# A change to a kernel

A Trainium2 kernel in Tile. Each change is traced through the code before it is run; then its result is given, and at the end why.

## The inputs

The reference program's inputs, by name, type and shape:

~~~text
x: float32 [625, 512]
src: int32 [20625]
dst: int32 [20625]
edge_type_4: int32 [20625]
edge_weight: float32 [20625]
L0_gnn_W_self: float32 [512, 512]
L0_gnn_b_self: float32 [512]
L0_gnn_W_rel: float32 [4, 512, 512]
L0_gnn_b_rel: float32 [4, 512]
L0_gnn_ln1_g: float32 [512]
L0_gnn_ln1_b: float32 [512]
L0_gnn_ln2_g: float32 [512]
L0_gnn_ln2_b: float32 [512]
L0_gnn_W_ffn1: float32 [512, 1024]
L0_gnn_b_ffn1: float32 [1024]
L0_gnn_W_ffn2: float32 [1024, 512]
L0_gnn_b_ffn2: float32 [512]
~~~

## The kernel

This version passes the check below. Parts that the changes do not touch are left out, as marked.

~~~python
from contextlib import ExitStack
import math
import concourse.bass as bass
import concourse.tile as tile
from concourse import mybir
from concourse.masks import make_identity
from concourse._compat import with_exitstack
F32 = mybir.dt.float32
F32R = mybir.dt.float32r
I32 = mybir.dt.int32
BF16 = mybir.dt.bfloat16
AF = mybir.ActivationFunctionType
ALU = mybir.AluOpType
P = 128
EG = 3
# ... lines 16 to 22 stand in the diff
        def edge_of(node, sign):
            q = min(node, n_nodes) / n_nodes
            return node * per_node + sign * (4.0 * math.sqrt(n_free * q * (1.0 - q)) + 1.0)
        self.window = []
        for j in range(n_tiles):
            lo = max((n for n in range(n_nodes) if edge_of(n, 1) <= j * P), default=0)
            hi = min((n for n in range(n_nodes) if edge_of(n, -1) > j * P + P - 1), default=n_nodes)
            self.window.append((lo, hi))
        self.gap = nb * P - n_nodes
        self.gap_at = 2 * P - 1
        self.first = [b * P - (self.gap if b > 1 else 0) for b in range(nb)]
        self.rows = [(self.gap - 1 if b == 2 else 0, P - (b == 1)) for b in range(nb)]
        inner = [j for j in range(n_tiles) if set(self.blocks_of(j)) <= set(range(1, nb - 1))]
        self.group0, self.groups = inner[0], len(inner) // EG
        for j in range(self.group0, self.group0 + EG * self.groups, EG):
            self.window[j:j + EG] = [(self.window[j][0], self.window[j + EG - 1][1])] * EG
        self.s1, self.s8 = round(P / per_node), round(8 * P / per_node)
        starts = [self.s8 * (j // 8) + self.s1 * (j % 8) for j in range(n_tiles)]
        self.base = min(w[0] - s for w, s in zip(self.window, starts))
        self.width = max(w[1] - s for w, s in zip(self.window, starts)) - self.base
        self.starts = [s + self.base for s in starts]
        self.blocks = [self.blocks_of(j) for j in range(n_tiles)]
        self.window = [(self.row(lo), self.row(hi - 1) + 1) for lo, hi in self.window]
    def blocks_of(self, j):
        lo, hi = self.window[j]
        return list(range(self.row(lo) // P, self.row(hi - 1) // P + 1))
    def row(self, node):
        return node + (self.gap if node >= self.gap_at else 0)
    def lines(self):
        outer = [(b, [j for j, bs in enumerate(self.blocks) if bs == [b]]) for b in (0, len(self.first) - 1)]
        return [(b, t[0], min(len(t), most)) for (b, t), most in zip(outer, LINES)]
ORDER = []
class Plan:
# ... lines 56 to 61 left out
    def op(self, engine, us, fn, after=(), take=(), give=(), lag=0.08, rank=None, order=False, level=None):
# ... lines 63 to 67 left out
        o.after = [(a, a.us if order and a.engine == engine else a.us + (0.0 if a.engine == engine == "PE" else a.lag))
                   for a in after if a is not None]
        o.n, o.at, o.nexts, o.buffers = len(self.ops), None, [], {}
        for a, _ in o.after:
# ... lines 72 to 82 left out
    def written(self):
        unused, done = {k: list(n) for k, n in self.tiles.items()}, set()
        for n in ORDER:
            o = self.ops[n]
            assert all(a in done for a, _ in o.after)
# ... lines 88 to 90 left out
            for k, of, at in ((*g, 0)[:3] for g in o.give if not isinstance(g, str)):
                unused[k].append(of.buffers[k][at] if isinstance(of, Plan.Op) else of)
# ... lines 93 to 95 left out
    def times(self):
        left, order, t = list(self.ops), [], 0.0
        free, buffers, back = {"POOL": 3.9, "DVE": 1.2}, dict(self.buffers), []
# ... lines 99 to 101 left out
        while left:
# ... lines 103 to 115 left out
            for o in can.values():
# ... lines 117 to 123 left out
                for k in o.give:
                    k, of, at = (k, None, 0) if isinstance(k, str) else (*k, 0)[:3]
                    back.append((t + o.us + o.lag, k, of.buffers[k][at] if isinstance(of, Plan.Op) else of))
# ... lines 127 to 129 left out
            if not can:
                times = [e[0] for e in back] + list(free.values())
                times += [max(a.at + d for a, d in o.after) for o in left
                          if o.after and all(a.at is not None for a, _ in o.after)]
# ... lines 134 to 136 left out
def gnn_layer(ctx, tc, x, edges, edge_line, edge_groups, w_self, w_rel, w_ffn1, w_ffn2, rows_in, bf_in, out, n_edges):
    nc = tc.nc
    N, D = out.shape
    R = w_rel.shape[0]
    F = w_ffn1.shape[2]
    NT = edges.shape[2]
    NB = -(-N // P)
    NP = NB * P
# ... lines 145 to 147 left out
    ep = EdgePlan(N, NT, n_edges - N, NB)
    plan = ep.blocks
    NC = R * NB
    HOTS = 8
    OUTER = (0, NB - 1)
    tiles_of = {b: [j for j in range(NT) if plan[j] == [b]] for b in OUTER}
# ... lines 154 to 157 left out
    const = ctx.enter_context(tc.tile_pool(name="const", bufs=1))
    work = ctx.enter_context(tc.tile_pool(name="work", bufs=2))
    dram = ctx.enter_context(tc.tile_pool(name="dram", bufs=1, space=bass.MemoryType.DRAM))
    ps = ctx.enter_context(tc.tile_pool(name="ps", bufs=1, space=bass.MemoryType.PSUM))
    ps_acc = ctx.enter_context(tc.tile_pool(name="ps_acc", bufs=1, space=bass.MemoryType.PSUM))
    ps_one = ctx.enter_context(tc.tile_pool(name="ps_one", bufs=1, space=bass.MemoryType.PSUM))
    ps_add = ctx.enter_context(tc.tile_pool(name="ps_add", bufs=1, space=bass.MemoryType.PSUM))
    mid = ctx.enter_context(tc.tile_pool(name="mid", bufs=1))
# ... lines 166 to 169 left out
        n = given.get(kind, 0)
        if laid_out and laid_out[0].now is not None and kind in laid_out[0].now:
            n = next(laid_out[0].now[kind])
        else:
            given[kind] = (n + 1) % len(own_buffers[kind])
        return own_buffers[kind][n]
    early_stack = ctx.enter_context(ExitStack())
    early = early_stack.enter_context(tc.tile_pool(name="early", bufs=1))
    xs = const.tile([P, NB, D], F32, name="xs")
    brel_bc = early.tile([P, R * D], F32, name="brel_bc")
    rows = const.tile([P, 5 * D], F32, name="rows")
    bf2_bc = early.tile([P, D], F32, name="bf2_bc")
    ed = const.tile([P, 4, NT], I32, name="ed")
    ws_sb = const.tile([P, KD, D], F32, name="ws_sb")
    bf = const.tile([P, KF + KD], F32, name="bf")
    bf1 = bf[:, :KF]
    w1_sb = const.tile([P, KD, F], F32, name="w1_sb")
    w2_sb = const.tile([P, KF, D], F32, name="w2_sb")
    def load_x(b0, b1):
        nc.sync.dma_start(xs[:, b0:b1, :], x[ep.first[b0]:ep.first[b0] + (b1 - b0) * P, :].rearrange("(b p) d -> p b d", p=P))
    def load_wr(r, ks=((0, KD),)):
        wr_sb.setdefault(r, None)
        if wr_sb[r] is None:
            wr_sb[r] = early.tile([P, KD, D], F32, tag="wr", name=f"wr_{r}", bufs=2)
        for k0, k1 in ks:
            nc.sync.dma_start(wr_sb[r][:, k0:k1, :],
                              w_rel[r, :, k0:k1, :])
    wr_sb = {}
    zeros = const.tile([P, D], BF16, name="zeros")
    nc.vector.memset(zeros, 0.0)
    lines = ep.lines()
    line, cells = [], []
# ... lines 202 to 212 stand in the diff
    def load_rows(to, n0, n1):
        nc.sync.dma_start(to, bass.AP(tensor=rows_in.tensor, offset=rows_in.offset + n0,
                                      ap=[[0, P], [1, n1 - n0]]))
    nc.scalar.dma_start(xs[:, 0, D // 2:], x[:P, D // 2:])
    nc.sync.dma_start(xs[:, 0, :D // 2], x[:P, :D // 2])
    load_wr(0, [(0, 1)])
# ... lines 219 to 230 stand in the diff
    load_rows(brel_bc[:, D:], D, R * D)
    load_rows(rows, R * D, (R + 5) * D)
    load_rows(bf2_bc, (R + 5) * D, (R + 6) * D)
    def later_loads(r):
        if r == 0:
            load_wr(2)
            clear_cells(1)
            nc.sync.dma_start(ws_sb, w_self)
            nc.sync.dma_start(bf, bf_in)
        if r == 1:
            load_wr(3)
            nc.sync.dma_start(w1_sb, w_ffn1)
        if r == 2:
            nc.sync.dma_start(w2_sb, w_ffn2)
    bself_bc, g1_bc, b1_bc, g2_bc, b2_bc = (
        rows[:, i * D:(i + 1) * D] for i in range(5))
    ident = const.tile([P, P], F32, name="ident")
    make_identity(nc, ident)
    ones = const.tile([P, 1], F32, name="ones")
    nc.vector.memset(ones, 1.0)
    gelu_of = const.tile([P, 1], F32, name="gelu_of")
    GROUP0, GROUPS = ep.group0, ep.groups
    INNER = NB - len(OUTER)
    xw = const.tile([P, 5, INNER], F32, name="xw")
    x_cols = const.tile([P, INNER, EG, 3], F32, name="x_cols")
    x_on = const.tile([P, INNER, EG - 1], F32, name="x_on")
    x_step = const.tile([P, INNER, EG], F32, name="x_step")
    x_row = const.tile([P, INNER], I32, name="x_row")
    x_one = const.tile([P, 4, INNER], F32, name="x_one")
    x_hots = const.tile([P, INNER, P], F32R, name="x_hots")
    x_group = const.tile([P, INNER], I32, name="x_group")
    x_edges = const.tile([P, INNER, EG, 4], I32, name="x_edges")
# ... lines 263 to 268 left out
    before = early.tile([P, P], F32, name="before")
    all_ones = early.tile([P, P], F32, name="all_ones")
    half = const.tile([P, 1], F32, name="half")
    nc.vector.memset(half, -0.5)
    node_row = const.tile([P, NP], F32, name="node_row")
    nc.gpsimd.iota(node_row, pattern=[[1, NP]], base=0, channel_multiplier=0,
# ... lines 275 to 291 left out
    def rsqrt_pow(t):
        v, y = t[:, 0:1], t[:, 1:2]
        nc.gpsimd.tensor_tensor(y, v, half, op=ALU.pow)
        return y
# ... lines 296 to 300 left out
    def transposed(dest, in_, name):
        n = dest.shape[1]
        nc.scalar.copy(dest, turn(in_, name, n)[:, :n, :])
    z = const.tile([P, NB, D], F32, name="z")
    own_buffers["T"] = [const.tile([P, KD, P + 1], F32, name=f"T_{b}") for b in range(NB)]
    hT = [t[:, :, :P] for t in own_buffers["T"]]
    rx = const.tile([P, NB, 3], F32, name="rx")
    def pre_norm(i, mean):
        for c in (slice(0, D // 2), slice(D // 2, D)) if i == 0 else (slice(0, D),):
            nc.vector.tensor_scalar(z[:, i, c], xs[:, i, c], mean, 0.0, op0=ALU.subtract, op1=ALU.max)
        nc.vector.tensor_scalar(rx[:, i, 0:1], var_of[i], EPS, None, op0=ALU.add)
        rsqrt_pow(rx[:, i, :])
    junk = ps_acc.tile([P, D], F32, tag="acc", name="junk")
    def centre_x(i):
        nc.scalar.activation(junk, xs[:, i, :], AF.Copy, accum_out=rx[:, i, 0:1])
        nc.scalar.activation(rx[:, i, 2:3], rx[:, i, 0:1], AF.Copy, scale=-1.0 / D)
        nc.scalar.activation(z[:, i, :], xs[:, i, :], AF.Relu, bias=rx[:, i, 2:3])
    def spread_x(i):
        nc.scalar.activation(junk, xs[:, i, :], AF.Square, bias=rx[:, i, 2:3], accum_out=rx[:, i, 0:1])
        nc.scalar.activation(rx[:, i, 0:1], rx[:, i, 0:1], AF.Copy, scale=1.0 / D, bias=EPS)
    var_of = {}
    def x_stats(i):
        st = work.tile([P, 2 if i == 0 else 1, 6], F32, tag="bn", name=f"st_x{i}", bufs=HOTS)
        w = D // st.shape[1]
        for h in range(st.shape[1]):
# ... lines 326 to 338 left out
    def table_rows(r, i, between=None):
        c = r * NB + i
        cuts = (0, 3 * D // 4, D) if c == NC - 1 else (0, D)
        at = [slice(*h) for h in zip(cuts, cuts[1:])]
        p = [buffer("ps") for h in at]
        for p_, h in zip(p, at):
# ... lines 345 to 359 left out
        for p_, h in zip(p, at):
            made_row.append(nc.vector.scalar_tensor_tensor(m[:, h], p_[:, :h.stop - h.start], rx[:, i, 1:2],
                                           brel_bc[:, r * D + h.start:r * D + h.stop], op0=ALU.mult, op1=ALU.add).ins)
            stored.append(nc.sync.dma_start(table[row0:row0 + P, h], m[:, h]).ins)
    begun = set()
    def accumulate(b, rows_, of, scale):
        halves = [h for h in range(rows_.start // (P // 2), rows_.stop // (P // 2))]
        of_kind = [[h for h in halves if ((b, h) in begun) == k] for k in (False, True)]
        for k, hs in enumerate(of_kind):
            if hs:
                at = slice(hs[0] * (P // 2), (hs[-1] + 1) * (P // 2))
                nc.vector.scalar_tensor_tensor(z[at, b, :], of[at, :], scale[at, :], z[at, b, :] if k else bself_bc[at, :],
                                               op0=ALU.mult, op1=ALU.add)
                begun.update((b, h) for h in hs)
    def self_part(i):
        p = []
        def half_of(k0):
            if k0 == 0:
                p.append(buffer("ps"))
            for k in range(k0, k0 + KD // 2):
                nc.tensor.matmul(p[0], hT[i][:, k, :], ws_sb[:, k, :],
                                 start=(k == 0), stop=(k == KD - 1))
        def added():
            accumulate(i, slice(0, P), p[0], rx[:, i, 1:2])
        return (lambda: half_of(0)), (lambda: half_of(KD // 2)), added
    fl = const.tile([P, 3, NT], F32, name="fl")
    src_f, dst_f, typ_f = fl[:, 0, :], fl[:, 1, :], fl[:, 2, :]
    wgt = ed[:, 3, :].bitcast(F32)
    row_i = const.tile([P, NT], I32, name="row_i")
    node_i = early.tile([P, 2, NT], I32, name="node_i")
    shift = early.tile([P, 2, NT], F32, name="shift")
    n_out = const.tile([1, 1], I32, name="n_out")
    lim = early.tile([P, 4, NT], F32, name="lim")
    limits = []
# ... lines 394 to 405 stand in the diff
        nc.vector.tensor_tensor(lim[:, 0, :], dst_f, lim[:, 0, :], op=ALU.is_lt)
        nc.vector.tensor_tensor(lim[:, 1, :], dst_f, lim[:, 1, :], op=ALU.is_ge)
        nc.vector.tensor_scalar(lim[:, 3, :], lim[:, 2, :], float(ep.width), None, op0=ALU.is_ge)
        nc.vector.tensor_scalar(lim[:, 2, :], lim[:, 2, :], 0.0, None, op0=ALU.is_lt)
        cnt = const.tile([P, 1], F32, name="cnt")
        nc.vector.reduce_sum(cnt, lim.rearrange("p a t -> p (a t)"), axis=mybir.AxisListType.X)
        def total():
            pcnt = buffer("ps")
            nc.tensor.matmul(pcnt[0:1, 0:1], cnt, ones, start=True, stop=False)
            nc.tensor.matmul(pcnt[0:1, 0:1], x_missing, ones, start=False, stop=False)
            for i in range(2 * len(lines)):
                nc.tensor.matmul(pcnt[0:1, 0:1], far[:, i:i + 1], ones, start=False, stop=(i == 2 * len(lines) - 1))
            return lambda: nc.vector.tensor_copy(n_out, pcnt[0:1, 0:1])
        return total
    banked_blocks = [(b, j0 + m, n - m) for (b, j0, n), (_, _, m) in zip(outer, lines) if n > m]
    NE = sum(n for _, _, n in banked_blocks)
    GW = D // NC
    scattered_to = max(window(lines[1][0], lines[1][1] + k)[1] for k in range(lines[1][2]))
    outer_tiles = [(b, j) for b, j0, n in banked_blocks for j in range(j0, j0 + n)]
    bank_of = []
    for b, j in outer_tiles:
        lo, hi = window(b, j)
        if not bank_of or bank_of[-1][0] != b or hi - bank_of[-1][1] > GW:
            bank_of.append([b, lo, hi])
        else:
            bank_of.append(bank_of[-1])
            bank_of[-1][2] = hi
    key = mid.tile([P, 3, NE], F32, name="key")
    sums_w = {}
    key_row = node_row[:, :GW * NC]
    w2 = mid.tile([P, 2, NE], F32R, name="w2")
    def outer_columns():
        ki = key[:, 0:2, :].bitcast(I32)
        nc.vector.tensor_copy(fl, ed[:, 0:3, :])
        nc.vector.tensor_scalar(shift, fl[:, 0:2, :], float(ep.gap_at), float(ep.gap), op0=ALU.is_ge, op1=ALU.mult)
# ... lines 441 to 443 left out
        for b, j0, n in banked_blocks:
            to, at = slice(k, k + n), slice(j0, j0 + n)
            nc.vector.tensor_scalar(ki[:, 0, to], node_i[:, 0, at], P - 1, None, op0=ALU.bitwise_and)
            nc.vector.tensor_scalar(ki[:, 1, to], node_i[:, 0, at], 7, None, op0=ALU.logical_shift_right)
            nc.vector.tensor_scalar(key[:, 2, to], lim[:, 0, at], float(b * P), None, op0=ALU.max)
# ... lines 449 to 454 left out
        for _, j0, n in banked_blocks:
            to, at = slice(k, k + n), slice(j0, j0 + n)
            nc.vector.scalar_tensor_tensor(key[:, 1, to], typ_f[:, at], float(NB), key[:, 1, to],
                                           op0=ALU.mult, op1=ALU.add)
            k += n
        nc.vector.scalar_tensor_tensor(key[:, 1, :], key[:, 2, :], float(NC), key[:, 1, :],
                                       op0=ALU.mult, op1=ALU.add)
    bank = {}
    def empty_bank(k):
        b, n0, n1 = bank_of[k]
        p, t = bank[b, n0], mid.tile([P, D], F32, tag="sum", name=f"sum_{b}_{n0}", bufs=SUM)
# ... lines 466 to 491 left out
    def node_hots(k0, n, box):
        box["oh"] = buffer("os")
        nc.vector.tensor_tensor(box["oh"][:, :n, :], key[:, 0, k0:k0 + n].unsqueeze(2).to_broadcast([P, n, P]),
                                node_row[:, :P].unsqueeze(1).to_broadcast([P, n, P]), op=ALU.is_equal)
# ... lines 496 to 506 left out
    def weighted_hots(k0, n, box):
        box["ohw"] = buffer("ohw")
        for k in range(k0, k0 + n):
            for part in range(2):
                nc.scalar.activation(box["ohw"][:, k - k0, part, :], box["oh"][:, k - k0, :], AF.Copy,
                                     scale=w2[:, part, k:k + 1].bitcast(F32))
# ... lines 513 to 526 left out
    for b, _, n in lines:
# ... lines 528 to 530 left out
        for of, name in ((place, "place"), (found, "found"), (weight, "weight")):
            of.append((mid if name == "weight" else early).tile([P, n], F32, name=f"{name}_{b}"))
        cell.append(mid.tile([P, n], I32, name=f"cell_{b}"))
        line_f.append(early.tile([P, 3, n + 2 * NEAR + 1], F32, name=f"line_f{b}"))
        line_key.append(early.tile([P, n + 2 * NEAR + 1], F32, name=f"line_key{b}"))
    def sliding(t, at, n, w):
        return bass.AP(tensor=t.tensor, offset=t.offset + at, ap=[list(t.ap[0]), [1, n], [1, w]])
    def line_columns(i, e):
        b, _, n = lines[i]
        own = slice(NEAR, NEAR + n)
        up = early.tile([P, 2, n + 2 * NEAR + 1], F32, tag="line_up", name=f"line_up{b}", bufs=1)
        nc.vector.tensor_copy(line_f[i], line[i][:, 0:3, :])
        nc.vector.tensor_scalar(up, line_f[i][:, 0:2, :], float(ep.gap_at), float(ep.gap), op0=ALU.is_ge, op1=ALU.mult)
        nc.vector.tensor_add(line_f[i][:, 0:2, :], line_f[i][:, 0:2, :], up)
        s, d, t = (line_f[i][:, f, :] for f in range(3))
        nc.vector.scalar_tensor_tensor(t, t, float(NP), s, op0=ALU.mult, op1=ALU.add)
        nc.vector.scalar_tensor_tensor(line_key[i], t, 1024.0, d, op0=ALU.mult, op1=ALU.add)
        part = early.tile([P, n], F32, tag="line_s", name=f"line_s{b}", bufs=1)
        at = early.tile([P, n], F32, tag="line_t", name=f"line_t{b}", bufs=1)
        near, ok, to = 1.5 * 2.0 ** 23, found[i], place[i]
        e.tensor_scalar(part, s[:, own], 0.5 - P / 2, 1.0 / P, op0=ALU.add, op1=ALU.mult)
        e.tensor_scalar(at, d[:, own], float(b * P + P), None, op0=ALU.is_lt)
        e.tensor_scalar(part, part, near, None, op0=ALU.add)
        e.scalar_tensor_tensor(to, s[:, own], float(NC * P - 1), t[:, own], op0=ALU.mult, op1=ALU.add)
        e.tensor_scalar(part, part, -near, None, op0=ALU.add)
        e.scalar_tensor_tensor(ok, d[:, own], float(b * P), at, op0=ALU.is_ge, op1=ALU.mult)
        e.scalar_tensor_tensor(at, d[:, own], float(-b * P), spill[i], op0=ALU.add, op1=ALU.subtract)
        e.scalar_tensor_tensor(to, part, float(P - P * NC * P), to, op0=ALU.mult, op1=ALU.add)
        e.tensor_add(to, to, at)
        e.tensor_mul(to, to, ok)
    def line_check(i):
        b, _, n = lines[i]
        d = line_f[i][:, 1, :]
        junk = early.tile([P, 2, n], F32, tag="line_j", name=f"line_j{b}", bufs=1)
        for k, at in enumerate((2 * NEAR + 1, NEAR + 1)):
            nc.vector.scalar_tensor_tensor(junk[:, k, :], d[:, NEAR:NEAR + n], 0.0, d[:, at:at + n], op0=ALU.add,
                                           op1=(ALU.is_equal, ALU.is_gt)[k], accum_out=far[:, 2 * i + k:2 * i + k + 1])
    def line_sums(i, k0, k1):
        n, at, key = k1 - k0, slice(k0, k1), line_key[i]
        same = early.tile([P, PIECE, 2 * NEAR + 1], F32, tag="same", name=f"same_{i}_{k0}", bufs=1)[:, :n, :]
        own = key[:, NEAR + k0:NEAR + k1].unsqueeze(2).to_broadcast([P, n, 2 * NEAR + 1])
        nc.vector.tensor_tensor(same, sliding(key, k0, n, 2 * NEAR + 1), own, op=ALU.is_equal)
        earlier = early.tile([P, PIECE], F32, tag="earlier", name=f"earlier_{i}_{k0}", bufs=1)[:, :n]
        nc.vector.reduce_sum(earlier, same[:, :, :NEAR], axis=mybir.AxisListType.X)
        nc.vector.scalar_tensor_tensor(earlier, earlier, 0.0, place[i][:, at], op0=ALU.is_equal, op1=ALU.mult)
        nc.vector.tensor_add(cell[i][:, at], earlier, spill[i][:, at])
        nc.vector.tensor_tensor(same[:, :, NEAR:], same[:, :, NEAR:],
                                sliding(line[i][:, 3, :].bitcast(F32), NEAR + k0, n, NEAR + 1), op=ALU.mult)
        nc.vector.reduce_sum(weight[i][:, at], same[:, :, NEAR:], axis=mybir.AxisListType.X)
    scattered = [[] for _ in lines]
    idle = const.tile([P, 32], BF16, name="idle")
    def scatter(i, k):
        s = nc.gpsimd.indirect_dma_start(
            out=cells[i][:, :], out_offset=bass.IndirectOffsetOnAxis(ap=cell[i][:, k:k + 1], axis=0),
# ... lines 585 to 604 left out
    for b, _, _ in lines:
        sums_w[b] = const.tile([P, NC, P], F32, name=f"sums_w{b}")
    rdeg = const.tile([P, NB], F32, name="rdeg")
    W = ep.width
    starts = early.tile([P, -(-NT // 8), 8], F32, name="starts")
    nc.gpsimd.iota(starts, pattern=[[ep.s8, -(-NT // 8)], [ep.s1, 8]], base=ep.base, channel_multiplier=0,
                   allow_small_or_imprecise_dtypes=True)
    dst_mod = const.tile([P, NT], F32, name="dst_mod")
    deg_tiles = [*range(GROUP0, GROUP0 + EG * GROUPS, EG), *range(GROUP0), *range(GROUP0 + EG * GROUPS, NT)]
    ND = len(deg_tiles)
    deg_at = [(slice(0, GROUPS), None), (slice(GROUPS, GROUPS + GROUP0), slice(0, GROUP0)),
              (slice(GROUPS + GROUP0, ND), slice(GROUP0 + EG * GROUPS, NT))]
# ... lines 617 to 619 left out
    outer_blocks = [0, 1, NB - 2, NB - 1]
    outer_deg = const.tile([P, len(outer_blocks)], F32, name="outer_deg")
    def degree_columns():
        nc.vector.tensor_sub(lim[:, 2, :], dst_f, starts.rearrange("p a b -> p (a b)")[:, :NT])
        nc.vector.tensor_sub(lim[:, 2, :], lim[:, 2, :], shift[:, 1, :])
        nc.vector.tensor_copy(row_w, node_row[:, :W])
        nc.vector.memset(w3, 0.0)
        nc.vector.memset(w3[:, deg_at[0][0], 3], 1.0)
        whole, rest = early.tile([P, ND], F32, name="deg_w"), lim[:, 3, :ND]
        for to, of in deg_at:
            if of is None:
                nc.vector.tensor_copy(rel[:, to], grouped(lim[:, 2, :])[:, :, 0])
                nc.vector.reduce_sum(whole[:, to], wgt_1, axis=mybir.AxisListType.X)
                nc.vector.tensor_add(whole[:, to], whole[:, to], grouped(wgt)[:, :, 0])
            else:
                nc.vector.tensor_copy(rel[:, to], lim[:, 2, of])
                nc.vector.tensor_copy(whole[:, to], wgt[:, of])
# ... lines 637 to 644 left out
    def group_columns():
        first = grouped(dst_f)[:, :, 0:1].to_broadcast([P, GROUPS, EG - 1])
        middle = grouped(dst_f)[:, :, EG // 2:EG // 2 + 1].to_broadcast([P, GROUPS, EG])
# ... lines 648 to 653 left out
        nc.vector.tensor_scalar(before, node_row[:, :P], xw[:, 4, 0:1], None, op0=ALU.is_gt)
# ... lines 655 to 657 left out
        for b, p, row in ((1, P - 1, ep.row(2 * P - 1)), (2, low - 1, 3 * P), (3, None, None)):
            to = xw[:, 0, b - 1:b]
            nc.vector.tensor_scalar(to, xw[:, 4, 0:1], float(b * P), None, op0=ALU.add)
            if row is not None:
                nc.vector.tensor_scalar(xw[:, 2, b - 1:b], to, float(b * P + p), float(row - b * P - p),
                                        op0=ALU.is_equal, op1=ALU.mult)
                nc.vector.tensor_add(to, to, xw[:, 2, b - 1:b])
    def degree_hots(j0, nj, oc):
        nc.vector.tensor_tensor(oc, rel[:, j0:j0 + nj].unsqueeze(2).to_broadcast([P, nj, W]),
                                row_w.unsqueeze(1).to_broadcast([P, nj, W]), op=ALU.is_equal)
        return j0, nj, oc
    pdeg = {}
    def degree_sums(j0, nj, oc):
        for j in range(j0, j0 + nj):
            s = ep.starts[deg_tiles[j]]
            lo, hi = max(s, 0), min(s + W, NP)
            for q in range(lo // D, (hi - 1) // D + 1):
# ... lines 675 to 679 left out
                nc.tensor.matmul(pdeg[q][:4, a - q * D:z_ - q * D], w3[:, j, :], oc[:, j - j0, a - s:z_ - s],
# ... lines 681 to 711 left out
    counts = const.tile([P, NB - 1], F32, name="counts")
# ... lines 713 to 719 left out
    def load_first_edges():
        for b in range(INNER):
            nc.gpsimd.indirect_dma_start(
                out=x_edges[:, b, :, :].rearrange("p q f -> p (q f)"), out_offset=None, in_=edge_groups[:, :],
                in_offset=bass.IndirectOffsetOnAxis(ap=x_group[:, b:b + 1], axis=0))
    def first_rows():
        wait_for(nc.vector.tensor_copy(x_cols, x_edges[:, :, :, 0:3]), made_row[-1:], "behind the last row")
        for f in range(2):
            nc.vector.tensor_scalar(x_step, x_cols[:, :, :, f], float(ep.gap_at), float(ep.gap), op0=ALU.is_ge, op1=ALU.mult)
            nc.vector.tensor_add(x_cols[:, :, :, f], x_cols[:, :, :, f], x_step)
        of_node = xw[:, 0, :]
        nc.vector.tensor_tensor(x_on, x_cols[:, :, 1:, 1], of_node.unsqueeze(2).to_broadcast([P, INNER, EG - 1]),
                                op=ALU.is_equal)
        nc.vector.tensor_tensor(xw[:, 2, :], x_cols[:, :, 0, 1], of_node, op=ALU.not_equal)
        nc.vector.tensor_mul(x_on, x_on, xw[:, 2, :].unsqueeze(2).to_broadcast([P, INNER, EG - 1]))
        nc.vector.scalar_tensor_tensor(x_step, x_cols[:, :, :, 2], float(NP), x_cols[:, :, :, 0], op0=ALU.mult, op1=ALU.add)
        chosen(x_row, x_step, x_one[:, 0, :])
    def chosen(to, of, t):
        nc.vector.tensor_sub(t, of[:, :, 0], of[:, :, 2])
        nc.vector.tensor_mul(t, t, x_on[:, :, 0])
        nc.vector.tensor_add(to, t, of[:, :, 2])
    def first_found():
# ... lines 742 to 744 left out
        for b in range(1, NB - 1):
            nc.vector.tensor_scalar(dst[:, b - 1:b], dst[:, b - 1:b], float(-b * P), None, op0=ALU.add)
        nc.vector.scalar_tensor_tensor(ok, dst, 0.0, ok, op0=ALU.is_ge, op1=ALU.mult)
        nc.vector.scalar_tensor_tensor(ok, dst, float(P), ok, op0=ALU.is_lt, op1=ALU.mult, accum_out=x_found)
# ... lines 749 to 751 left out
        nc.vector.tensor_tensor(x_hots, dst.unsqueeze(2).to_broadcast([P, INNER, P]),
                                node_row[:, :P].unsqueeze(1).to_broadcast([P, INNER, P]), op=ALU.is_equal)
    def first_degrees():
        nc.vector.tensor_mul(x_on, x_on, x_edges[:, :, 1:, 3].bitcast(F32))
        nc.vector.reduce_sum(x_deg, x_on, axis=mybir.AxisListType.X)
        nc.vector.tensor_add(rdeg[:, 1:NB - 1], rdeg[:, 1:NB - 1], x_deg)
        nc.vector.tensor_scalar(rdeg, rdeg, 1.0, None, op0=ALU.max)
        nc.vector.reciprocal(rdeg, rdeg)
    def degree_end():
# ... lines 761 to 763 left out
        def spread_rows():
            pr = buffer("ps")
            for b in range(NB):
                nc.tensor.transpose(pr[:, 4 * b:4 * b + 4], dg[:, ep.first[b]:ep.first[b] + P], ident[:4, :4])
            sums = pr[:, :4 * NB].rearrange("p (b k) -> p b k", k=4)
            nc.vector.memset(counts, 0.0)
            for b in range(NB - 1):
                lo, hi = ep.rows[b]
                nc.vector.scalar_tensor_tensor(counts[:hi, b:b + 1], xw[:hi, 4, 0:1], float(lo), sums[:hi, b, 3:4],
# ... lines 773 to 775 left out
    def rsqrt_steps(box, first, on="DVE"):
        def col(j):
            return box["t"][:, j:j + 1]
        def guess():
            v, y = col(0), col(1)
            nc.vector.tensor_scalar(y.bitcast(I32), v.bitcast(I32), 1, None, op0=ALU.logical_shift_right)
            nc.vector.tensor_scalar(y.bitcast(I32), y.bitcast(I32), -1.0, float(0x5F3759DF - 2 ** 31),
                                    op0=ALU.mult, op1=ALU.add)
        def improve(three):
            v, y, a = col(0), col(1), col(2)
            if on == "ACT":
                nc.scalar.activation(a, y, AF.Square)
                nc.scalar.activation(a, a, AF.Copy, scale=v, bias=-three)
                nc.scalar.activation(y, a, AF.Copy, scale=y)
# ... lines 790 to 795 left out
    def pow_step(got):
        return [("r3", "POOL", POW, lambda: rsqrt_pow(got["t"]), ["mean"])]
    def first_norm(zi, name, got, halves=False, root="DVE"):
# ... lines 799 to 806 left out
        def scaled():
            got["x1"] = zi
            for c in (slice(0, D // 2), slice(D // 2, D)) if halves else (slice(0, D),):
# ... lines 810 to 823 left out
    def feed_forward(x1T_b, box, members, name, halves=False, first=False, root="DVE", low=0):
# ... lines 825 to 832 left out
        def act(f):
            if first:
                nc.scalar.activation(bf1[:, f:f + 1], pus[f][:, nn:nn + 1], AF.Identity, bias=bf1[:, f:f + 1], scale=-1.0)
            nc.scalar.activation(box["gT"][:, f, low:nn], pus[f][:, low:nn], AF.Gelu, bias=bf1[:, f:f + 1])
        def down(i):
            at, zi, xi, store = members[i]
            n = at.stop - at.start
            cols = [slice(*c) for c in zip(cuts, cuts[1:])] if halves else [slice(0, D)]
            po, got = {}, {}
            def part(h, f0, f1):
                c = cols[h]
                w = c.stop - c.start
                if f0 == 0:
                    po[h] = buffer("ps")
                for f in range(f0, f1):
                    nc.tensor.matmul(po[h][:n, :w], box["gT"][:, f, at], w2_sb[:, f, c],
                                     start=(f == 0), stop=(f == KF - 1))
            def summed(h):
                c = cols[h]
                if h == 0:
                    got["y"] = buffer("ow")
                    got["st"] = work.tile([P, 2, 6], F32, tag="bn", name=f"st_y{name}_{i}", bufs=HOTS)
# ... lines 855 to 859 left out
            def mean_():
                got["mean"], got["t"] = aggregate(got["st"][:, :len(cols), :], f"y{name}_{i}", root == "POOL")
# ... lines 862 to 865 left out
            def scaled():
                for c in (slice(0, 5 * D // 8), slice(5 * D // 8, D)) if halves else cols:
                    nc.vector.scalar_tensor_tensor(got["y"][:, c], got["a"][:, c], got["t"][:, 1:2], xi[:, c],
                                                   op0=ALU.mult, op1=ALU.add)
                    store(got["y"], c)
            n_f = 4 if halves else 2
            parts = [(h, f, f + n_f, n_f * 0.87 * (cols[h].stop - cols[h].start) / D, lambda h=h, f=f: part(h, f, f + n_f))
                     for h in range(len(cols)) for f in range(0, KF, n_f)]
            norm = []
            for h in range(len(cols)):
                w = (cols[h].stop - cols[h].start) / D
                norm.append((f"y{h}", "DVE", 0.69 * w, lambda h=h: summed(h),
                             [f"po{h}", "z"] + ([f"y{h - 1}"] if h else [])))
                norm.append((f"st{h}", "DVE", 0.70 * w, lambda h=h: stats_(h), [f"y{h}"]))
            norm.append(("mean", "DVE", 0.38, mean_, [f"st{h}" for h in range(len(cols))]))
            norm += [] if halves else pow_step(got) if root == "POOL" else rsqrt_steps(got, "mean", root)
            norm.append(("a", "DVE", 0.75, centred, ["mean"]))
            norm += root_steps(got, "mean") if halves else []
            norm.append(("scaled", "DVE", 0.9 if halves else 0.76, scaled, ["a", "r3"]))
            norm.append(("stored", "SP", 0.0, None, ["scaled"]))
            return parts, norm
        return [(lambda f=f: up(f), lambda f=f: act(f)) for f in range(KF)], [down(i) for i in range(len(members))]
    def store_block(b, o, c):
        (lo, hi), at = ep.rows[b], ep.first[b]
        whole = hi if hi - lo == P else lo + (hi - lo) // 16 * 16
        nc.sync.dma_start(out[at + lo:at + whole, c], o[lo:whole, c])
        if whole < hi:
            nc.scalar.dma_start(out[at + whole:at + hi, c], o[whole:hi, c])
    DG = 15
    MS = 10
    SPINS = 4
    OD = 4
    OD1 = 3
    OH = 3
    SUM = 3
# ... lines 901 to 907 stand in the diff
    GATHER = 1.26
    SLACK = 1.2
# ... lines 910 to 921 stand in the diff
    later_groups = [(a, min(2, NE - a)) for a in range(0, NE, 2)]
    pieces = [(0, 0, FIRST_PIECE)]
    for i, (_, _, n) in enumerate(lines):
        pieces += [(i, k, min(k + PIECE, n)) for k in range(0 if i else FIRST_PIECE, n, PIECE)]
    columns = []
    own_buffers.update(od1=[mid.tile([P, GW * NC], F32R, name=f"od1_{i}") for i in range(OD1)],
                       os=[mid.tile([P, 2, P], F32, name=f"os_{i}") for i in range(2)],
                       od=[mid.tile([P, OD_W * NC], F32R, name=f"od_{i}") for i in range(OD)],
                       ohw=[mid.tile([P, 2, 2, P], F32R, name=f"ohw_{i}") for i in range(OH)])
    pre_box = {}
    def pre_hots(i):
        pre_box[i] = {}
        node_hots(*later_groups[i], pre_box[i])
        weighted_hots(*later_groups[i], pre_box[i])
    def next_columns():
        i, k0, k1 = pieces.pop(0)
        line_sums(i, k0, k1)
        columns.extend((i, k) for k in range(k0, k1))
    with tc.manual_schedule(engines={PE, DVE, ACT, mybir.EngineType.Pool}):
        nc.scalar.activation(gelu_of, ones, AF.Gelu)
        group_constants()
        warm = ps_one.tile([P, D], F32, tag="one", name="warm")
        for _ in range(WARM):
            nc.tensor.matmul(warm[:, :176], zeros[:, :P], zeros[:, :176], start=True, stop=True)
# ... lines 946 to 953 stand in the diff
                step = r * NB + i
                def next_transposed():
                    transposed(hT[i + 1], z[:, i + 1, :], f"h{i + 1}")
                table_rows(r, i, next_transposed if r == 0 and i + 1 < NB else None)
                while hots and (hots[0][0] + 3 <= step or step == DEGREES_AT):
# ... lines 959 to 974 stand in the diff
                if step == COLUMNS_OF_EDGES_AT:
                    outer_columns()
                    edge_columns()
                if step == GROUPS_AT:
                    group_columns()
                    degree_columns()
                if step in DEGREE_HOTS_AT:
                    j0, nj = chunks[DEGREE_HOTS_AT.index(step)]
                    hots.append((step, degree_hots(j0, nj, early.tile([P, nj, W], BF16, tag="oc", name=f"oc_{j0}", bufs=2))))
                if step in OUTER_HOTS_AT:
                    j0, nj = outer_chunks[OUTER_HOTS_AT.index(step)]
                    degree_hots(j0, nj, outer_hots[:, j0 - GROUPS:j0 - GROUPS + nj, :])
                if step in ADDS_AT:
                    for b in range(*((0, 2), (2, 4), (4, NB))[ADDS_AT.index(step)]):
                        nc.vector.tensor_add(xs[:, b, :], xs[:, b, :], b2_bc)
                if step == SELF_AT:
                    for k in range(KD):
                        w_k = ws_sb[:, k, k * P:(k + 1) * P]
                        nc.vector.tensor_add(w_k, w_k, ident)
                if step in HOTS_AT:
                    pre_hots(HOTS_AT.index(step))
                if (r, i) == (3, 0):
                    for g_bc in (g1_bc, g2_bc):
                        nc.scalar.mul(g_bc, g_bc, 1.0 / RS)
                    nc.vector.tensor_add(b1_bc, b1_bc, bf2_bc)
                if step == DEGREES_AT:
                    spread_rows = degree_end()
                if step == SPREAD_AT:
                    spread_rows()
                    for k in range(len(lines)):
                        line_check(k)
                if step == FIRST_AT:
                    first_edges()
                    load_first_edges()
                if step == R * NB - 3:
                    total_outside = count_outside()
            later_loads(r)
        assert not columns
        assert not pieces and len(DEGREE_HOTS_AT) == len(chunks)
# ... lines 1014 to 1016 left out
    for j in range(NT):
        if len(plan[j]) > 1 or plan[j][0] not in OUTER:
            of_sum.setdefault(tuple(plan[j]), []).append(j)
    inner = [b for b in range(NB) if b not in OUTER]
    inner = [*inner[:1], *inner[:0:-1]]
    order_of = sorted(of_sum, key=lambda bs: (not set(bs) & set(OUTER), -bs[0] if set(bs) & set(OUTER) else
                                              inner.index(bs[0]) if len(bs) == 1 else 0.5 + 0.1 * bs[0]))
# ... lines 1024 to 1026 left out
    for kind, count in (("eh", EH), ("el", EL)):
        own_buffers[kind] = [edge.tile([P, D], F32R, name=f"{kind}_{i}", bufs=1) for i in range(count)]
# ... lines 1029 to 1033 left out
    todo = Plan(dict(tr=0, acc=1, one=1), in_turn)
# ... lines 1035 to 1037 left out
    rows_of_first = op("DVE", 2.2, first_rows, after=[op("cells", FIRSTS, None)], rank=(0.3,), level=0.2)
# ... lines 1039 to 1045 left out
    def read_outside():
        at_["outside"] = nc.values_load(n_out[0:1, 0:1], min_val=0, max_val=4 * P * NT)
# ... lines 1048 to 1055 left out
    adds = {b: [] for b in range(NB)}
    absorbed = op("POOL", 0.1, after_stores, rank=(0, -1))
    def gather(j, ms):
        ms[j] = buffer("ms")
        nc.gpsimd.indirect_dma_start(
            out=ms[j], out_offset=None, in_=table[:, :],
            in_offset=bass.IndirectOffsetOnAxis(ap=row_i[:, j:j + 1], axis=0))
    def first_row(j, ms, box):
        box["sum"] = buffer("add")
        nc.scalar.activation(box["sum"], ms[j], AF.Copy, scale=wgt_g[:, (j - GROUP0) // EG, 0:1])
# ... lines 1066 to 1075 left out
    def high_of_row(j, ms, box):
        box["high"] = buffer("eh")
        nc.scalar.activation(box["high"], ms[j], AF.Copy, scale=weight_of(j))
# ... lines 1079 to 1084 left out
        to = box["sum"]
# ... lines 1086 to 1089 left out
    def edge_hots(bs, units, ohs, parts):
# ... lines 1091 to 1093 left out
        d, row = (dst_f, node_row[:, bs[0] * P:(bs[0] + 1) * P]) if len(bs) == 1 else (dst_mod, node_row[:, :P])
# ... lines 1095 to 1103 left out
        nc.vector.tensor_tensor(
            ohs[0][:, :ng, :], d.unsqueeze(2).to_broadcast([P, ng, P]),
            row.unsqueeze(1).to_broadcast([P, ng, P]), op=ALU.is_equal)
    def edge_sum(bs, first, last, q, ohs, of):
        if first:
            acc[bs] = ps_acc.tile([P, D], F32, tag="acc", name=f"acc{bs[0]}_{len(bs)}")
        w, of = ohs[0][:, q, :], of()
        nc.tensor.matmul(acc[bs], w.bitcast(F32) if of.dtype == F32 else w, of, start=first, stop=last)
# ... lines 1112 to 1122 left out
    def gather_first(b, ms):
        ms[-b] = buffer("ms")
        nc.gpsimd.indirect_dma_start(
            out=ms[-b], out_offset=None, in_=table[:, :],
            in_offset=bass.IndirectOffsetOnAxis(ap=x_row[:, b - 1:b], axis=0))
    def add_to(b, of, rows_):
        accumulate(b, rows_, of(), rdeg[:, b:b + 1])
    def spin(n):
        p = ps_one.tile([P, D], F32, tag="one", name="spin")
        for _ in range(n):
# ... lines 1133 to 1138 left out
    for bs in order_of:
# ... lines 1140 to 1147 left out
        if len(bs) == 1:
# ... lines 1149 to 1155 left out
            products(bs, passes, False, b - 1, [x_hots], box, None, dict(high=high_op, low=h, hots=first_ready),
                     dict(high=[], low=[("eh", high_op), ("el", h)]), rank)
            n += 1
        for k, unit in enumerate(units):
# ... lines 1160 to 1176 left out
            for q, (j, g) in enumerate(zip(unit, got)):
# ... lines 1178 to 1197 left out
            m = products(bs, passes, end, k - k0, ohs, box, unit[0], dict(high=high_op, low=h, hots=hots_op) if parts else dict(sum=h, hots=hots_op),
                         dict(high=[], low=[("eh", high_op), ("el", h)] + back) if parts else dict(sum=[("ms", got[-1])] + back), rank,
                         hots_uses if unit is some[-1] else [])
            hots_uses.append(m)
            if bs == order_of[-1] and k + SPINS >= len(units):
                for _ in range(3 if end else 1):
                    op("PE", 0.55, lambda: spin(5), after=[m], take=["one"], give=["one"], rank=rank, level=9)
        m_, m = m, None
        for q, b in enumerate(bs):
            half_ = slice(0, P) if len(bs) == 1 else slice(H, P) if q == 0 else slice(0, H)
# ... lines 1208 to 1210 left out
    def chunk_load(b, c, n):
        t = const.tile([P, CH, D], F32, tag="tr", name=f"tr_{b}_{c}", bufs=LA)
# ... lines 1213 to 1218 left out
    landed = op("cells", CELLS, None)
    banked, before_ = [op("SP", 0.3, lambda: load_sums(1), after=[landed, sum_op], lag=6.5, rank=(0, -1))], None
    for i, (k0, n_) in enumerate(later_groups):
# ... lines 1222 to 1234 left out
        for k in range(k0, k0 + n_):
# ... lines 1236 to 1242 left out
            if last:
                steps = {}
                e = op("DVE", 0.38, lambda k=k, steps=steps: (steps.update(zip("ac", empty_bank(k))), steps["a"]()),
# ... lines 1246 to 1265 left out
    for b in OUTER:
        adds[b].append(op("DVE", 0.75, lambda b=b: add_to(b, lambda: acc[b,], slice(0, P)),
# ... lines 1268 to 1278 left out
    for b in range(NB):
# ... lines 1280 to 1289 left out
        for k0, k1 in parts_:
            t = op("PE", 0.46 / len(parts_), lambda got=got, p=p, b=b, k0=k0, k1=k1: p.update(
                {k0: turn(got["x1"][:, k0 * P:k1 * P], f"x1_{b}_{k0}", k1 - k0)}),
# ... lines 1293 to 1302 left out
    for blocks in together:
        members, n = [], 0
        last = blocks == together[-1]
        for b in blocks:
            nb_ = P
            members.append((slice(n, n + nb_), z[:, b, :], xs[:, b, :], lambda o, c, b=b: store_block(b, o, c)))
# ... lines 1309 to 1327 left out
        for i, (parts, norm) in enumerate(downs):
            made, d, po_op = {}, d_last, {}
            behind = down_last
            for h, f0, f1, us, fn in parts:
                d = op("PE", us, fn, after=gel[f0:f1] + [d, behind], take=["ps"] if f0 == 0 else [],
                       give=[("gT", up_0)] if f1 == KF and h == parts[-1][0] else [], rank=None)
# ... lines 1334 to 1349 left out
    met = dict.fromkeys(("od1", "od", "ohw"), 0)
# ... lines 1351 to 1354 left out
    with tc.If(at_["outside"] > 0):
        NG = N // NB
        dg = const.tile([P, NB], F32, name="dg_all")
# ... lines 1358 to 1360 left out
        with tc.For_i(0, NT, 1) as j:
            gi = const.tile([P, 1], I32, name="gi")
            nc.vector.tensor_copy(gi, row_i[:, bass.ds(j, 1)])
            gw = const.tile([P, 2], F32, name="gw")
            nc.vector.tensor_copy(gw[:, 0:1], ed[:, 1, bass.ds(j, 1)])
            nc.vector.tensor_copy(gw[:, 1:2], wgt[:, bass.ds(j, 1)])
            gm = buffer("ow")
            nc.gpsimd.indirect_dma_start(
                out=gm, out_offset=None, in_=table[:, :],
                in_offset=bass.IndirectOffsetOnAxis(ap=gi[:, 0:1], axis=0))
            go = own_buffers["gT"][0].rearrange("p f q -> p (f q)")[:, :NP]
            nc.vector.tensor_scalar(go, node_row, gw[:, 0:1], gw[:, 1:2],
                                    op0=ALU.is_equal, op1=ALU.mult)
            pd = buffer("ps")
            for b in range(NB):
# ... lines 1376 to 1379 left out
            nc.vector.tensor_add(dg[:NG], dg[:NG], pd[:NG, :NB])
        nc.vector.tensor_scalar(dg, dg, 1.0, None, op0=ALU.max)
        nc.vector.reciprocal(dg, dg)
        with tc.For_i(0, NB, 1) as b:
            xb = buffer("ms")
            nc.sync.dma_start(xb, x[bass.ds(b * NG, P), :])
# ... lines 1386 to 1388 left out
            rsqrt_pow(rt)
# ... lines 1390 to 1399 left out
            nc.vector.tensor_copy(rd, dg[:, bass.ds(b, 1)])
            ext = buffer("ms")
            nc.vector.tensor_copy(ext, z[:, bass.ds(b, 1), :].rearrange("p b d -> p (b d)"))
            nc.vector.scalar_tensor_tensor(zb, ext, rd, zb, op0=ALU.mult, op1=ALU.add)
            got = {}
            for _, _, _, step, _ in first_norm(zb, "again", got):
                step()
# ... lines 1407 to 1409 left out
            ups, downs = feed_forward(
                lambda: x1T_, box,
                [(slice(0, P), zb, xb, lambda o, c: nc.sync.dma_start(out[bass.ds(b * NG, NG), :], o[:NG]))], "again")
# ... lines 1413 to 1415 left out
            for parts, norm in downs:
                for *_, step in parts:
                    step()
                for _, _, _, step, _ in norm:
                    if step:
                        step()
# ... lines 1422 to 1425 left out
def kernel(**inputs):
# ... lines 1427 to 1431 left out
    n_nodes = a["x"].shape[0]
    n_edges = a["src"].shape[0]
    nt = -(-n_edges // P)
    def tiled(v, fill):
        v = _np.concatenate([v, _np.full(nt * P - n_edges, fill, v.dtype)])
        v = v.reshape(nt, P).copy()
        at = slice(ep.group0, ep.group0 + EG * ep.groups)
# ... lines 1439 to 1450 left out
    edge_line = []
    for _, j0, n in ep.lines():
        part = slice(j0 * P, min((j0 + n) * P, n_edges))
        room = n * P + 2 * NEAR + 1 - (part.stop - part.start)
        edge_line.append(_np.stack([
            _np.concatenate([fill[:NEAR], v[part], fill[NEAR:]]) for v, fill in (
# ... lines 1457 to 1459 left out
    edge_line = _np.concatenate(edge_line, axis=1)
    x = _np.concatenate([a["x"], _np.zeros((-n_nodes % P, a["x"].shape[1]), a["x"].dtype)])
    rows = _np.concatenate([a[k].reshape(-1) for k in _ROWS])[None]
    bf = _np.ascontiguousarray(_np.concatenate([a[k].reshape(-1, P).T for k in ("L0_gnn_b_ffn1", "L0_gnn_b_ffn2")], axis=1))
    for k in _WS:
        w = a[k].reshape(*a[k].shape[:-2], -1, P, a[k].shape[-1])
        a[k] = _np.ascontiguousarray(_np.moveaxis(w, -2, -3))
    arrays, args = {}, []
    for name, v in [("x", x), ("edges", edges), ("edge_line", edge_line), ("edge_groups", edge_groups), *((k, a[k]) for k in _WS), ("rows", rows), ("bf", bf)]:
        arrays[f"in_{name}_dram"] = v
        args.append(nc.dram_tensor(f"in_{name}_dram", v.shape, mybir.dt.from_np(v.dtype), kind="ExternalInput").ap())
    for i, (shape, dtype) in enumerate(_OUTS):
        dt = mybir.dt.from_np(_np.dtype(dtype))
        args.append(nc.dram_tensor(f"out_{i}_dram", shape, dt, kind="ExternalOutput").ap())
# ... lines 1474 to 1477 left out
~~~

## The check

Each version is built for the chip and then run in the instruction-level simulator with its race detector on. The run must end, and the outputs must be finite and agree with the reference within bounds. A version can fail by a data race, a semaphore race, a deadlock, NaN or inf, wrong values, a read of memory that it has not written, or a refusal by the build. The simulator fills memory that was never written with NaN and refuses most reads of bytes that still belong to an earlier tile. Tile gives a tile its slot at its first write; tiles of one tag take their slots in the order in which the code first writes them, while other ready work may be reordered; a deadlock over slots is found when the kernel is built. The race detector takes semaphore waits and drains, with what follows from them, as order. Queue order serves between TensorE's matmuls and transposes, except in the row-tile case below; on another engine it does not order a compute instruction's write after an earlier compute instruction's read, whatever the distance. It also counts as data races, when nothing orders them, two engines on one PSUM bank and 32-partition quadrant, reads included; two matmuls from different row tiles of one tiling mode into one bank and quadrant; and two Pool instructions in which different Q7 cores both read or both write the same 16 partitions, the cores being counted from each operand's start partition. A wait on an engine's compute instruction covers its earlier compute instructions. Most reads of SBUF or PSUM bytes last written under another tensor's name are refused, padding included.

## Change 1, to the kernel above

~~~diff
--- before.py
+++ after.py
@@ -16,7 +16,7 @@
 NEAR = 63
 PAUSE = 200
 PIECE = 8
-LINES = 999, 15
+LINES = 999, 13
 class EdgePlan:
     def __init__(self, n_nodes, n_tiles, n_free, nb):
         per_node = 1.0 + n_free / n_nodes
@@ -202,11 +202,12 @@
     for b, _, n in lines:
         line.append(early.tile([P, 4, n + 2 * NEAR + 1], I32, name=f"line_{b}"))
         cells.append(dram.tile([P * NC * P + P * n, 1], F32, name=f"cells_{b}"))
-    def load_line(i):
+    def load_line(i, f0=0, f1=4):
         at = sum(n * P + 2 * NEAR + 1 for _, _, n in lines[:i])
         n = lines[i][2]
-        nc.sync.dma_start(line[i], bass.AP(tensor=edge_line.tensor, offset=edge_line.offset + at,
-                                           ap=[[n, P], [edge_line.shape[1], 4], [1, n + 2 * NEAR + 1]]))
+        nc.sync.dma_start(line[i][:, f0:f1, :],
+                          bass.AP(tensor=edge_line.tensor, offset=edge_line.offset + f0 * edge_line.shape[1] + at,
+                                  ap=[[n, P], [edge_line.shape[1], f1 - f0], [1, n + 2 * NEAR + 1]]))
     def clear_cells(i):
         nc.sync.dma_start(cells[i][:P * NC * P, :].rearrange("(p c n) o -> p c (n o)", p=P, n=D // 2),
                           zeros.bitcast(F32).unsqueeze(1).to_broadcast([P, 2 * NC * P // D, D // 2]))
@@ -219,12 +220,14 @@
     load_wr(0, [(1, 2)])
     load_x(1, 2)
     load_wr(0, [(2, 3)])
-    load_line(0)
     load_wr(0, [(3, 4)])
+    load_line(0, 0, 3)
     load_x(2, 3)
     load_rows(brel_bc[:, :D], 0, D)
-    load_x(3, NB)
+    load_line(0, 3, 4)
+    load_x(3, 4)
     clear_cells(0)
+    load_x(4, NB)
     nc.sync.dma_start(ed, edges)
     load_wr(1)
     load_line(1)
@@ -394,12 +397,10 @@
     for j in range(NT):
         b0, b1 = plan[j][0], plan[j][-1]
         limits.append(window(b0, j) if b0 == b1 == OUTER[1] else (b0 * P, (b1 + 1) * P))
-    def set_limits(a):
-        j0 = 0
-        for j in range(1, NT + 1):
-            if j == NT or limits[j][a] != limits[j0][a]:
-                nc.scalar.activation(lim[:, a, j0:j], node_row[:, :j - j0], AF.Copy, scale=0.0, bias=float(limits[j0][a]))
-                j0 = j
+    def set_limits(a, of=slice(None)):
+        at = [j for j in range(1, NT) if limits[j][a] != limits[j - 1][a]]
+        for j0, j in [*zip([0, *at], [*at, NT])][of]:
+            nc.scalar.activation(lim[:, a, j0:j], node_row[:, :j - j0], AF.Copy, scale=0.0, bias=float(limits[j0][a]))
     def edge_columns():
         nc.vector.scalar_tensor_tensor(row_i, typ_f, float(NP), src_f, op0=ALU.mult, op1=ALU.add)
     def count_outside():
@@ -901,7 +902,7 @@
     WARM = 24
     EH, EL = 4, 3
     LAND, LATE = 3.6, ((8, 3.5), (56, 2.5), (120, 0.5))
-    HOTS_AT, SELF_AT, ADDS_AT = (13, 14, 16), 13, (15, 17, 18)
+    HOTS_AT, SELF_AT, ADDS_AT = (14, 15, 16), 15, (5, 9, 16)
     OHS = 3
     OW = 4
     GT = 2
@@ -910,12 +911,12 @@
     LATER = 0.3
     WHOLE = 3
     POW, ROOTS = 0.9, (("ACT", "ACT", "POOL", "ACT", "ACT"), ("ACT",) * 5)
-    CELLS, FIRSTS = 1.5, 5.0
+    CELLS, FIRSTS = 4.0, 0.5
     FIRST_PIECE = 4
-    COLUMNS_AT, LINE_AT, DEGREE_HOTS_AT = (0, 1, 4, 7, 10, 11, 13), 8, (9, 12)
-    COLUMNS_OF_EDGES_AT, GROUPS_AT, LOAD_AT, LIMITS_AT = 5, 6, 15, (4, 6)
-    DEGREES_AT, SPREAD_AT, FIRST_AT, OUTER_HOTS_AT = 14, 16, 17, (15, 16)
-    NORM_AT, ROOT_AT = ((0, 2), (1, 3), (2, 4)), ((1, 2), (2, 3), (3, 4))
+    COLUMNS_AT, LINE_AT, DEGREE_HOTS_AT = (0, 1, 4, 7, 10, 11, 13), 8, (5, 6)
+    COLUMNS_OF_EDGES_AT, GROUPS_AT, LOAD_AT, LIMIT_CUT = 2, 3, 15, 18
+    DEGREES_AT, SPREAD_AT, FIRST_AT, OUTER_HOTS_AT = 9, 11, 13, (6, 8)
+    NORM_AT, ROOT_AT = ((0, 2), (1, 3), (2, 4)), ((1, 2, 3), (2, 3, NB))
     chunks = [(j0, min(DG, GROUPS - j0)) for j0 in range(0, GROUPS, DG)]
     ODG = -(-(ND - GROUPS) // len(OUTER_HOTS_AT))
     outer_chunks = [(j0, min(ODG, ND - j0)) for j0 in range(GROUPS, ND, ODG)]
@@ -946,8 +947,10 @@
         pre_norm(0, x_stats(0))
         pre_norm(1, x_stats(1))
         hots = []
+        set_limits(0, slice(LIMIT_CUT))
         for k, n in ((0, 1), (1, 1), (2, 2)):
             transposed(hT[0][:, k:k + n, :], z[:, 0, k * P:(k + n) * P], f"h0_{k}")
+        set_limits(0, slice(LIMIT_CUT, None))
         line_columns(0, nc.vector)
         for r in range(R):
             for i in range(NB):
@@ -959,16 +962,17 @@
                     degree_sums(*hots.pop(0)[1])
                 if step in dict(NORM_AT):
                     centre_x(dict(NORM_AT)[step])
-                if step in dict(ROOT_AT):
-                    spread_x(dict(ROOT_AT)[step])
-                    rsqrt_pow(rx[:, dict(ROOT_AT)[step], :])
-                if step in LIMITS_AT:
-                    set_limits(LIMITS_AT.index(step))
+                for _, b0, b1 in (a for a in ROOT_AT if a[0] == step):
+                    for b in range(b0, b1):
+                        spread_x(b)
+                    nc.gpsimd.tensor_tensor(rx[:, b0:b1, 1], rx[:, b0:b1, 0], half.to_broadcast([P, b1 - b0]), op=ALU.pow)
+                    if b1 == NB:
+                        set_limits(1)
                 if step == LINE_AT:
                     line_columns(1, nc.vector)
                 if step in COLUMNS_AT:
                     next_columns()
-                for _ in range(2 if step < 3 else len(columns)):
+                for _ in range((1, 2, 4)[step] if step < 3 else len(columns)):
                     scatter(*columns.pop(0))
                 if step == LOAD_AT:
                     load_sums(0)
~~~

### Trace

1. The hunks, in order.
   - `LINES` 15 to 13: line 1 covers at most 13 tiles, so `line`, `cells`, `place`, `weight` and `cell` of line 1 shrink, while `NE`, `key`, `w2`, `bank_of` and `later_groups` may grow.
   - `load_line` gets a field range `f0:f1`, and touches `line[i]`.
   - Load order: `line[0]` arrives as fields 0 to 2 and later field 3; `clear_cells(0)` goes before the last block of `x`.
   - `set_limits` gets a slice of its runs; it writes `lim[:, a]`.
   - `HOTS_AT`, `SELF_AT` and `ADDS_AT` move, touching `os`, `ohw`, `ws_sb` and `xs`.
   - Plan times and step numbers change, with `LIMIT_CUT` new; these move `fl`, `key`, `rel`, `oc`, `outer_hots`, `pdeg`, `counts` and `x_edges`.
   - `set_limits(0, ...)` is called before the loop in two parts.
   - In the loop, one Pool `pow` covers a range of blocks, `set_limits(1)` follows the last root, and the early scatter counts become 1, 2, 4.

2. Sizes. The old `NORM_AT` ends with block 4, `first_norm` needs blocks up to `NB - 1`, and `group_columns` treats inner blocks 1 to 3. So NB is 5, INNER 3. `load_wr` runs to 3, so R is 4, steps run 0 to 19 and NC is 20.

3. `load_line`. Can the split address the wrong field? The source starts at `f0 * edge_line.shape[1] + at`, with row step `edge_line.shape[1]` and count `f1 - f0`. For (0, 3) it reads rows 0, 1, 2; for (3, 4) row 3 at offset `3 * shape[1] + at`. The destination `line[i][:, f0:f1, :]` has the same `[P, f1 - f0, n + 2*NEAR + 1]`. Dim 0 alone is the partition, as the Trainium skill's SBUF page demands. `line_columns` reads `line[i][:, 0:3, :]`, and `line_sums` reads `line[i][:, 3, :]`. Both parts are loaded in code before those reads, and Tile makes the waits. The default call still loads all four fields.

4. `clear_cells(0)` against `scatter`. It is issued before the loop, and the first scatter of line 0 is in step 0. Line 1 is cleared in `later_loads(0)`, after step 4, while its columns come at the sixth and seventh `next_columns` calls, steps 11 and 13. Both orders remain, and the `cells` are Tile-pool tiles with tracked accesses.

5. Pieces. `COLUMNS_AT` has seven entries. Line 1 with 15 gave (0,8), (8,15); with 13 it gives (0,8), (8,13): still two pieces. The assertion `not pieces` keeps its count. Columns queue: step 0 adds 4, pops 1, leaves 3; step 1 adds 8, pops 2, leaves 9; step 2 adds none, pops 4, leaves 5; step 3 pops 5. Step 4 onward pops all, the last at 13, so `assert not columns` holds and `pop(0)` never meets an empty list. `(1, 2, 4)[step]` is indexed only below 3.

6. Norms. Step 0 runs `centre_x(2)`; step 1 `centre_x(3)`, then `spread_x(2)` and the `pow` on `rx[:, 2:3, 1]`; step 2 `centre_x(4)`, then `spread_x(3)`, `spread_x(4)` and `rx[:, 3:5, 1]`. Is any root read too early? `table_rows(0, 2)` runs at the head of step 2, after the root of step 1. `table_rows(0, 3)` and `(0, 4)` run in steps 3 and 4. `next_transposed` at step i reads `z` of block i+1, centred in step i−1. Every reader follows its writer.

7. The new Pool operand. `rx[:, b0:b1, 1]` is `[P, 1]` or `[P, 2]`, matching `half.to_broadcast([P, b1 - b0])`. All operands are fp32 SBUF from partition 0, so each core serves its own partitions, and `pow` on Pool is already used by `rsqrt_pow`. The column form reads column 0 and writes column 1, as `t[:, 0:1]` and `t[:, 1:2]` did.

8. Can Pool stall in a cycle? A step-0 scatter waits for `clear_cells(0)`, issued before the loop, and for `cell[0]` and `weight[0]`, which DVE writes behind `table_rows(0, 0)`; the `pow` that this waits for is block 0's, which stands earlier in Pool's order. The step-1 `pow` then follows the scatter in line. That costs time only.

9. `set_limits`. The old loop emitted a run at each change and at NT; `zip([0, *at], [*at, NT])` gives the same runs. Slices `[:18]` and `[18:]` cover all once. Inputs are `node_row`, whose iota stands earlier in the code, with scale 0 and immediate bias. `lim[:, 0]` is read by `outer_columns`, now at step 2, after both parts. `lim[:, 1]` is written in step 2 and read in `count_outside` at step 17. Formerly it was written at step 6, after `outer_columns` at step 5; now it precedes `outer_columns` in the same step. A scratch use of `lim[:, 1]` in the omitted lines of `outer_columns` would spoil it. The printed lines use `lim[:, 0]` there and `lim[:, 2]` and `lim[:, 3]` in `degree_columns`, so no printed line overwrites it.

10. Edge columns. `outer_columns` at step 2 writes `fl` and `shift`; `group_columns` and `degree_columns` at step 3 read them, plus `starts` from an earlier iota. `rel` is then ready for `degree_hots` at 5 and 6. The `oc` tag has two buffers for two chunks. The `while` pops the first at step 8 and the second at step 9, before `degree_end` at 9. `DEGREE_HOTS_AT` keeps length 2, equal to the unchanged chunk count.

11. Outer hots move from 15 and 16 to 6 and 8, now before `degree_end`. They read `rel` and `row_w`, both made at 3. Their storage and consumer stand in omitted lines. No printed line writes `rel` or `row_w` after step 3, so the contents stay the same at the earlier time.

12. PSUM. `junk` in tag `acc` is last written at step 2, and the transposes of `hT` end at step 3, while `degree_sums` starts at step 8. The moves leave these uses apart in code, and Tile orders two engines' accesses to one bank of a tile.

13. Step 11 runs `spread_rows` and then both `line_check`s; `line_columns(1)` was at 8, so `line_f[1]` exists. `first_edges` and `load_first_edges` at 13 follow `counts`. `x_edges` is read in the plan by `first_rows`, behind Tile's wait; `FIRSTS` and `CELLS` are planned times, which steer the plan's order.

14. `ADDS_AT`: blocks 0 and 1 at step 5, 2 and 3 at 9, 4 at 16. The last `xs` statistic read is `spread_x(4)` at step 2, so no norm sees the added bias; every block is added once. `SELF_AT` 15 adds the identity to `ws_sb`, loaded after step 4; the printed loop holds no `self_part` call, so its matmuls come in the plan, after it.

15. `LINES` again. Host arrays use the same `ep.lines()`. Banked tiles of the last block rise by two if it has at least 15. `pre_hots` at 14, 15, 16 uses three groups and three `ohw` buffers; growth of NE cannot remove a group. More banks than before might meet `SUM = 3` in tag `sum`; the taking and giving lines are omitted. `empty_bank` allocates per bank with `bufs=SUM`, a rotating tag meant for reuse. Space growth is a few hundred bytes.

16. Weighing. No printed line leads to a failure. The riskiest moved access is `set_limits(1)` ahead of `outer_columns`, closed on the printed lines by `outer_columns` reading only `lim[:, 0]`; next is the two-tile growth of the banked part, whose plan is generated from `NE`. A pass is expected, with remaining risk in wrong values or a slot refusal from those omitted parts.

Verdict before the run: it passes the check (chance of passing: 77 in 100).

### Result

The version passed the check.

## Why change 1 passed

A near version read memory that it had not written, or went out of bounds:

~~~text
RuntimeError: Attempt to read data for sbuf tensor rx_159 (id: 48) accessed memory that's uninitialized
~~~

From that version to this one:

~~~diff
--- before.py
+++ after.py
@@ -917,5 +917,5 @@
     COLUMNS_OF_EDGES_AT, GROUPS_AT, LOAD_AT, LIMIT_CUT = 2, 3, 15, 18
     DEGREES_AT, SPREAD_AT, FIRST_AT, OUTER_HOTS_AT = 9, 11, 13, (6, 8)
-    NORM_AT, ROOT_AT = ((0, 2), (1, 3), (2, 4)), ((1, 2, 3), (3, 3, NB))
+    NORM_AT, ROOT_AT = ((0, 2), (1, 3), (2, 4)), ((1, 2, 3), (2, 3, NB))
     chunks = [(j0, min(DG, GROUPS - j0)) for j0 in range(0, GROUPS, DG)]
     ODG = -(-(ND - GROUPS) // len(OUTER_HOTS_AT))
~~~

The tightest roots are those for blocks 2 and 3, each one step before its first read; the near version moved block 3's. `table_rows(r, i, ...)` stands at the head of each step. It uses `rx[:, i, 1:2]` as a per-partition scalar, and the `ROOT_AT` loop comes later in the same step. A block must therefore be rooted at a step below its own number in the first pass.

`ROOT_AT = ..., ((1, 2, 3), (2, 3, NB))` does this. Block 2 is rooted in step 1, and blocks 3 and 4 in step 2, each before its `table_rows(0, i)`. `NORM_AT` centres block 4 in step 2 just ahead of its `spread_x`, so that chain is also in order.

The near version had `(3, 3, NB)`, so in step 3 the code read `rx[:, 3, 1:2]` before the `pow` had written it. The message names `rx_159` as uninitialized. It does not name the reader; the `scalar_tensor_tensor` in `table_rows(0, 3)` is likely.

The deciding rule comes from the code order together with the message: Tile can make a read wait only for a write traced earlier, and here there was none. The kernel before the change rooted block 3 at step 2 through its entry `(2, 3)`.

On a chip. No chip run of this version is shown, and a pass in the simulator leaves that open.

The trace in hindsight. The forecast was right. Step 6 decided it: it set `table_rows(0, 3)` at the head of step 3 against `rx[:, 3:5, 1]` written in step 2, the exact order that the near version broke. Recounted, the column queue 3, 9, 5, 0, the pops at steps 8 and 9, and the three `pre_hots` groups hold. Step 16 ranked `set_limits(1)` as riskiest, though the root order had the smaller margin. Step 9 left a possible scratch use of `lim[:, 1]` in omitted lines, step 11 the storage of the outer hots, and step 15 the bank slots with `SUM = 3`. The pass settles these doubts for this check.

To carry over. When per-block work is merged and moved between numbered steps, compare each block's write step with its first read, and check which of the two comes first inside a shared step.
